# A change to a kernel

A Trainium2 kernel in raw Bass. Each change is traced through the code before it is run; then its result is given, and at the end why.

## The inputs

The reference program's inputs, by name, type and shape:

~~~text
L0_attn_x: float32 [4, 1024, 128]
L0_attn_qkv_w: float32 [128, 16, 192]
L0_attn_qkv_b: float32 [16, 192]
L0_attn_out_w: float32 [16, 64, 128]
L0_attn_out_b: float32 [128]
L0_ffn_w_gate: int32 [384, 128]
L0_ffn_w_up: int32 [384, 128]
L0_ffn_w_down: int32 [128, 384]
L1_attn_ln_w: float32 [128]
L1_attn_ln_b: float32 [128]
L1_attn_w_slow: float32 [128, 3088]
L1_attn_w_out: float32 [1024, 128]
L1_ffn_Wg: float32 [128, 8]
L1_ffn_W1: float32 [8, 128, 256]
L1_ffn_b1: float32 [8, 256]
L1_ffn_W2: float32 [8, 256, 128]
L1_ffn_b2: float32 [8, 128]
~~~

## The kernel

This version passes the check below. Parts that the changes do not touch are left out, as marked.

~~~python
from contextlib import ExitStack
import concourse.bass as bass
from concourse import mybir
F32 = mybir.dt.float32
F32R = mybir.dt.float32r
BF16 = mybir.dt.bfloat16
I32 = mybir.dt.int32
ALU = mybir.AluOpType
ACT = mybir.ActivationFunctionType
AX = mybir.AxisListType
P = 128
E = 128
B, S = 4, 1024
ROWS = S // P
H, D = 16, 64
PAIRS = H // 2
HID = 384
NHID = HID // P
X, XH, NXB = 8, 256, 2
TOP = 2
QG = 2
GB = ROWS // QG
EPS = 1e-5
SCALE = D ** -0.5
INT_SCALE = 1.0 / 127.0
MASKED = -0.7 * 3.4028234663852886e38
COLUMNS = 2 * H + X * NXB + 2
CREDIT = 1
SCORES = 2 * ROWS
FLIPS = GB + 2 * GB
def flips_before(qb):
    return qb if qb < GB else GB + 2 * (qb - GB)
def block_kernel(nc, x, qkv_w, qkv_b, out_w, out_b, w_gate, w_up, w_down, ln_w, ln_b, w_slow, w_out,
                 Wg, W1, b1, W2, b2, out):
    top = ExitStack()
    with top:
        def sem(name):
            return top.enter_context(nc.semaphore(name))
        def sbuf(name, shape, dt=F32, where=top):
            return where.enter_context(nc.sbuf_tensor(name, shape, dt))
        def psum(name, shape, dt=F32):
            return top.enter_context(nc.psum_tensor(name, shape, dt))
# ... lines 43 to 62 left out
def layer0(nc, sem, sbuf, kept, x, qkv_w, qkv_b, out_w, out_b, w_gate, w_up, w_down, ln_w, ln_b, w_slow, w_out, Wg, b1, b2, late):
# ... lines 64 to 67 left out
    with ctx:
        def sb(name, shape, dt=F32):
            return sbuf(name, shape, dt, ctx)
        ident_bf = sb("ident_bf", [P, P], BF16)
        mask = sb("mask", [P, P], BF16)
# ... lines 73 to 130 left out
        def group(qb):
            return qb // GB, (GB if qb < GB else 0)
        def columns_of(qb):
            half = 512 * (qb % 2) if qb < GB else 0
            return slice(half, half + P * (qb + 1))
        with nc.Block() as block:
            @block.sync
            def _(sp):
# ... lines 139 to 147 left out
                sp.dma_start(stage[2 * H:2 * H + X * NXB, :], b1.rearrange("x (j p) -> (x j) p", p=P)).then_inc(stage_loaded, 16)
                sp.dma_start(stage[COLUMNS - 2:COLUMNS - 1, :], ln_w.unsqueeze(0)).then_inc(stage_loaded, 16)
                sp.dma_start(stage[COLUMNS - 1:COLUMNS, :], ln_b.unsqueeze(0)).then_inc(stage_loaded, 16)
                sp.dma_start(outb_bc[:], out_b.unsqueeze(0).broadcast_to([P, E])).then_inc(small_loaded, 16)
                sp.dma_start(bv_bc[:].rearrange("p (h d) -> p h d", h=H),
                             qkv_b[:, 2 * D:3 * D].unsqueeze(0).broadcast_to([P, H, D])).then_inc(small_loaded, 16)
                with sp.Fori(0, B) as b:
                    with sp.Fori(0, PAIRS) as n:
# ... lines 156 to 161 left out
            def _(pool):
# ... lines 163 to 181 left out
                for c in range(3):
                    pool.dma_start(slow_sb[:, c, :].rearrange("p (h d) -> p h d", h=H),
                                   slow_v[:, :, c * D:(c + 1) * D]).then_inc(late_loaded, 16)
                pool.dma_start(beta_w[:].unsqueeze(2), slow_v[:, :, 3 * D:3 * D + 1],
                               allow_slow_non_contiguous=True).then_inc(late_loaded, 16)
                pool.dma_start(wout_sb[:], w_out.rearrange("(n p) e -> p n e", p=P)).then_inc(late_loaded, 16)
                pool.dma_start(wg_sb[:], Wg).then_inc(late_loaded, 16)
                pool.dma_start(b2_sb[:], b2).then_inc(late_loaded, 16)
                with pool.Fori(0, B) as b:
# ... lines 191 to 193 left out
                    pool.tensor_tensor(xn[:], xn_all[:, bass.ds(b, 1), :, :].rearrange("p a r e -> p (a r) e"),
                                       zero[:].unsqueeze(1).broadcast_to([P, ROWS, E]), ALU.add).then_inc(xn_placed, 1)
                    pool.wait_ge(small_loaded, 32)
                    pool.tensor_tensor(x1[:, bass.ds(b, 1), :, :].rearrange("p a r e -> p (a r) e"),
                                       x1[:, bass.ds(b, 1), :, :].rearrange("p a r e -> p (a r) e"),
                                       outb_bc[:].unsqueeze(1).broadcast_to([P, ROWS, E]), ALU.add).then_inc(xob_ready, 1)
                    with pool.Fori(0, PAIRS) as n:
                        pool.wait_ge(pair_loaded, 80 * (b * PAIRS + n + 1))
# ... lines 202 to 205 left out
            def _(act):
# ... lines 207 to 209 left out
                def keep_part(it, n, h, c):
                    act.wait_ge(proj_made, 4 * it + 2 * c + h + 1)
                    act.wait_ge(bq_scaled, 1)
                    bias = (bq8, bk)[c]
                    act.activation((q_st, k_hi)[c][h][:], pair[h][:], ACT.Identity, bias=bias[:, bass.ds(2 * n + h, 1)]
                                   ).then_inc(hi_kept, 1)
                def softmax(it, qb, h):
                    i = 2 * qb + h
                    act.wait_ge(max_ready, it * SCORES + i + 1)
                    act.activation(probs[:, h, qb % 2, 0:P * (qb + 1)], pair[h][:, columns_of(qb)], ACT.Exp,
                                   bias=neg_max[:, i:i + 1], accum_out=row_sum[:, i:i + 1]).then_inc(probs_ready, 1)
                def keep_flip(it, qb, h):
                    g, key0 = group(qb)
                    lo = 0 if g == 0 else GB
                    act.wait_ge(flipped1, it * FLIPS + flips_before(qb) + (h if g else 0) + 1)
                    at = P * (qb % GB)
                    act.activation(probs_T[:, h, key0 + lo:key0 + qb + 1, at:at + P],
                                   flip[1][:, 0:P * (qb + 1 - lo)].rearrange("p (k q) -> p k q", q=P),
                                   ACT.Copy).then_inc(flip1_kept, 1)
                def keep_recip(it, g):
                    act.wait_ge(recip_flipped, it * QG + g + 1 + CREDIT)
                    act.wait_ge(att_kept, it * QG + g + CREDIT)
                    act.activation(recip_T[:], misc[:], ACT.Copy).then_inc(recipT_kept, 1)
                def begin(it):
                    for qb in range(2):
                        for h in range(2):
                            softmax(it, qb, h)
# ... lines 237 to 264 left out
                with act.Fori(0, B) as b:
# ... lines 266 to 275 left out
                    with act.Fori(0, PAIRS - 1) as n:
                        unit(b * PAIRS + n, n, True)
                    unit(b * PAIRS + PAIRS - 1, PAIRS - 1, False)
            @block.vector
            def _(dve):
# ... lines 281 to 286 left out
                with dve.Fori(0, B) as b:
# ... lines 288 to 298 left out
                    for r in range(ROWS):
                        last = dve.tensor_scalar(xn_all[:, bass.ds(b, 1), r, :].rearrange("p a e -> p (a e)"), rows[r],
                                                 mv[:, r, 0:1], rstd[:, r:r + 1], ALU.subtract, ALU.mult)
                    last.then_inc(xn_ready, 1)
                dve.wait_ge(ints_loaded, 48)
# ... lines 304 to 313 left out
                def keep_rest(it, n, h, c):
                    dve.wait_ge(hi_kept, 4 * it + 2 * c + h + 1)
                    rows = slice(D, P) if c == 0 else slice(0, P)
                    bias = (bq8, bk)[c]
                    dve.scalar_tensor_tensor((q_st, k_lo)[c][h][rows, :], pair[h][rows, :], bias[rows, bass.ds(2 * n + h, 1)],
                                             (q_st, k_hi)[c][h][rows, :].bitcast(F32), ALU.add, ALU.subtract
                                             ).then_inc(lo_kept, 1)
                def maximum(it, qb, h):
                    i = 2 * qb + h
                    dve.wait_ge(scores_ready, it * SCORES + i + 1)
                    dve.tensor_reduce(out=neg_max[:, i:i + 1], in_=pair[h][:, columns_of(qb)], axis=AX.X,
                                      op=ALU.max, negate=True).then_inc(max_ready, 1)
                def keep_flip(it, qb, h):
                    g, key0 = group(qb)
                    hi = qb + 1 if g == 0 else GB
                    dve.wait_ge(flipped0, it * FLIPS + flips_before(qb) + (h if g else 0) + 1)
                    at = P * (qb % GB)
                    dve.tensor_copy(probs_T[:, h, key0:key0 + hi, at:at + P],
                                    flip[0][:, 0:P * hi].rearrange("p (k q) -> p k q", q=P)).then_inc(flip0_kept, 1)
                def invert(it, g):
                    dve.wait_ge(probs_ready, it * SCORES + 2 * GB * (g + 1) + CREDIT)
                    dve.wait_ge(recip_flipped, it * QG + g + CREDIT)
                    dve.reciprocal(recip[:], row_sum[:, 2 * GB * g:2 * GB * (g + 1)]).then_inc(recip_step, 1)
                    dve.wait_ge(recip_step, it * QG + g + 1)
                    dve.tensor_copy(recip_x[:], recip[:].unsqueeze(2).broadcast_to([P, 2 * GB, D])).then_inc(recip_ready, 1)
                def normalise(it, n, g):
                    dve.wait_ge(recipT_kept, it * QG + g + 1 + CREDIT)
                    dve.wait_ge(pv_ready, it * QG + g + 1)
                    dve.tensor_tensor(att_T[:, bass.ds(n, 1), 512 * g:512 * (g + 1)].rearrange("p a q -> p (a q)"),
                                      accum[:], recip_T[:], ALU.mult).then_inc(att_kept, 1)
                def begin(it, n):
                    for qb in range(2):
                        for h in range(2):
                            maximum(it, qb, h)
                    dve.wait_ge(v_made, it + 1 + CREDIT)
                    for f in range(2):
                        dve.tensor_tensor(v_sb[:, GB * f:GB * (f + 1), :], flip[f][:].rearrange("p (r d) -> p r d", r=GB),
                                          bv_bc[:, bass.ds(n * 2 * D, 2 * D)].unsqueeze(1).broadcast_to([P, GB, 2 * D]),
                                          ALU.add).then_inc(v_kept, 1)
                def unit(it, n, more):
# ... lines 354 to 360 left out
                    maximum(it, 4, 1)
                    invert(it, 0)
                    maximum(it, 5, 0)
                    normalise(it, n, 0)
# ... lines 365 to 371 left out
                    for h in range(2):
                        if more:
                            keep_rest(it + 1, n + 1, h, 0)
                        keep_flip(it, ROWS - 1, h)
                    invert(it, 1)
                    if more:
                        for h in range(2):
# ... lines 379 to 382 left out
                with dve.Fori(0, B) as b:
# ... lines 384 to 393 left out
                    with dve.Fori(0, PAIRS - 1) as n:
                        unit(b * PAIRS + n, n, True)
                    unit(b * PAIRS + PAIRS - 1, PAIRS - 1, False)
                    dve.wait_ge(xob_ready, b + 1)
                    for f in range(2):
# ... lines 399 to 402 left out
            def _(pe):
# ... lines 404 to 417 left out
                def project(it, h, c):
                    if c:
                        pe.wait_ge(lo_kept, 4 * it + h + 1)
                    for half in range(2):
                        last = pe.matmul(pair[h][:, 512 * half:512 * (half + 1)],
                                         lhsT=w_qk[:, c, h, :, :].rearrange("p c d -> p (c d)"),
                                         rhs=xnT[:, 512 * half:512 * (half + 1)], start=True, stop=True)
                    last.then_inc(proj_made, 1)
                def project_values(it):
                    for r in range(ROWS):
                        last = pe.matmul(flip[r // GB][:, P * (r % GB):P * (r % GB + 1)], lhsT=xnT[:, P * r:P * (r + 1)],
                                         rhs=w_v[:].rearrange("p h d -> p (h d)"), start=True, stop=True)
                    last.then_inc(v_made, 1)
                def score(it, qb, h):
                    if qb < 2:
                        pe.wait_ge(lo_kept, 4 * it + 2 + h + 1)
                    elif qb < GB:
                        pe.wait_ge(probs_ready, it * SCORES + 2 * (qb - 2) + h + 1 + CREDIT)
                    else:
                        pe.wait_ge(probs_ready, it * SCORES + 2 * (qb - 1) + h + 1 + CREDIT)
                    L = P * (qb + 1)
                    at = columns_of(qb).start
                    for lo in range(0, L, 512):
                        w = max(2 * P, min(512, L - lo))
                        for k, part in enumerate((k_hi, k_lo)):
                            pe.matmul(pair[h][:, at + lo:at + lo + w], lhsT=q_st[h][:, P * qb:P * (qb + 1)],
                                      rhs=part[h][:, lo:lo + w], start=k == 0, stop=k == 1 and lo + 512 < L)
                    pe.matmul(pair[h][:, at + L - P:at + L], lhsT=ident_bf[:], rhs=mask[:], start=False, stop=True
                              ).then_inc(scores_ready, 1)
                def flip_probs(it, qb, h):
                    pe.wait_ge(probs_ready, it * SCORES + 2 * qb + h + 1 + CREDIT)
                    at0 = it * FLIPS + flips_before(qb) + CREDIT
                    todo = [(h, at0, 0, qb + 1)] if qb < GB else [(0, at0 + h, 0, GB), (1, at0 + h, GB, qb + 1)]
                    for f, before, lo, hi in todo:
                        pe.wait_ge((flip0_kept, flip1_kept)[f], before)
                        for k in range(lo, hi):
                            last = pe.transpose(flip[f][:, P * (k - lo):P * (k - lo + 1)],
                                                probs[:, h, qb % 2, P * k:P * (k + 1)], ident[:])
                        last.then_inc((flipped0, flipped1)[f], 1)
                def flip_recip(it, g):
                    pe.wait_ge(recip_ready, it * QG + g + 1)
                    pe.wait_ge(recipT_kept, it * QG + g + CREDIT)
                    for qb in range(GB):
                        last = pe.transpose(misc[:, P * qb:P * (qb + 1)],
                                            recip_x[:, 2 * qb:2 * qb + 2, :].rearrange("p h d -> p (h d)"), ident[:])
                    last.then_inc(recip_flipped, 1)
                def weigh(it, g):
                    done = it * FLIPS + flips_before(GB * (g + 1)) + CREDIT
                    pe.wait_ge(flip0_kept, done)
                    pe.wait_ge(flip1_kept, done)
                    pe.wait_ge(att_kept, it * QG + g + CREDIT)
                    keys, key0 = GB * (g + 1), group(g * GB)[1]
                    for k in range(keys):
                        at = P * max(0, k - GB * g)
                        for h in range(2):
                            last = pe.matmul(accum[D * h:D * (h + 1), at:512], lhsT=v_sb[:, k, D * h:D * (h + 1)],
                                             rhs=probs_T[:, h, key0 + k, at:512], start=k == 0, stop=k == keys - 1)
                    last.then_inc(pv_ready, 1)
                def begin(it):
                    for qb in range(2):
                        for h in range(2):
                            score(it, qb, h)
                    project_values(it)
# ... lines 481 to 517 left out
                with pe.Fori(0, B) as b:
# ... lines 519 to 531 left out
                    for j in range(NHID):
                        for h, w_T in enumerate((gate_T, up_T)):
                            if j == 0:
                                pe.wait_ge(lo_kept, 4 * PAIRS * b + 2 + h + 1)
                            elif h == 0:
                                pe.wait_ge(silu_ready, b * NHID + j)
                            else:
                                pe.wait_ge(hid_kept, b * NHID + j + CREDIT)
                            for half in range(2):
                                last = pe.matmul(pair[h][:, 512 * half:512 * (half + 1)], lhsT=w_T[:, P * j:P * (j + 1)],
                                                 rhs=xnT[:, 512 * half:512 * (half + 1)], start=True, stop=True)
                            last.then_inc((gate_ready, up_ready)[h], 1)
                    pe.wait_ge(silu_ready, (b + 1) * NHID)
                    pe.wait_ge(hid_kept, (b + 1) * NHID + CREDIT)
                    begin(b * PAIRS)
                    with pe.Fori(0, PAIRS - 1) as n:
                        unit(b * PAIRS + n, True)
                    unit(b * PAIRS + PAIRS - 1, False)
                    pe.wait_ge(outw_loaded, 16)
                    pe.wait_ge(att_kept, (b + 1) * PAIRS * QG + CREDIT)
                    for r in range(ROWS):
                        dst = flip[r // GB][:, P * (r % GB):P * (r % GB + 1)]
                        for n2 in range(PAIRS):
                            pe.matmul(dst, lhsT=att_T[:, n2, P * r:P * (r + 1)], rhs=outw_sb[:, n2, :], start=n2 == 0, stop=False)
                        for j in range(NHID):
                            last = pe.matmul(dst, lhsT=hid_T[:, j, P * r:P * (r + 1)], rhs=down_T[:, P * j:P * (j + 1)],
                                             start=False, stop=j == NHID - 1)
                        if r % GB == GB - 1:
                            last.then_inc(branch_ready, 1)
def layer1(nc, sem, sbuf, kept, W1, W2, late, out):
# ... lines 562 to 564 left out
    HD = H * D
    PARTS = 3 * B
    XS = X // B
    PRODS = 2 * B - 1
    SUMS = B - 1
    STEPS = SUMS * (SUMS + 1) // 2 - SUMS
    HALVES = 2 * B
    ctx = ExitStack()
    with ctx:
        def sb(name, shape, dt=F32):
            return sbuf(name, shape, dt, ctx)
        w1_sb = sb("w1_sb", [P, X, XH])
        w2_sb = sb("w2_sb", [P, X, NXB, E])
# ... lines 578 to 584 left out
        h_T = sb("h_T", [P, B * P])
        small = sb("small", [P, B * (H + X)])
        sig = sb("sig", [P, 2, B * H])
        beta = sb("beta", [P, B, H])
        gate = sb("gate", [P, B, X])
        stat4 = sb("stat4", [P, 4, B])
        above = sb("above", [P, B, X, X])
        equal = sb("equal", [P, B, X, X])
# ... lines 593 to 606 left out
        U = sb("U", [P, B, B, H])
        tmp = sb("tmp", [P, B, B, H])
        M = sb("M", [P, B, H])
# ... lines 610 to 612 left out
        earlier_step, earlier_made = sem("earlier_step"), sem("earlier_made")
        u_cleared, norm_step, gate_step, row_step = sem("u_cleared"), sem("norm_step"), sem("gate_step"), sem("row_step")
        inv_step, varn_step = sem("inv_step"), sem("varn_step")
        varn_ready, rstdn_ready, varh_ready, rstdh_ready = sem("varn_ready"), sem("rstdn_ready"), sem("varh_ready"), sem("rstdh_ready")
        nrm_ready, hat_ready, resid_ready = sem("nrm_ready"), sem("hat_ready"), sem("resid_ready")
        nrm_flipped, hat_flipped, nrmT_kept, hT_kept = sem("nrm_flipped"), sem("hat_flipped"), sem("nrmT_kept"), sem("hT_kept")
        small_made, small_kept, beta_low, beta_exp = sem("small_made"), sem("small_kept"), sem("beta_low"), sem("beta_exp")
        logit_ready, gate_exp = sem("logit_ready"), sem("gate_exp_l1")
        score_ready, score_flipped, scoreT_kept = sem("score_ready"), sem("score_flipped"), sem("scoreT_kept")
        part_ready, low_ready, e_ready = sem("part_ready"), sem("low_ready"), sem("e_ready")
# ... lines 623 to 629 left out
        out_v = out.rearrange("s (t p) e -> t p s e", p=P)
        def heads(ap):
            return ap.rearrange("p (h d) -> p h d", h=H)
        def rows_of(t):
            return x1[:, :, bass.ds(t, 1), :].rearrange("p s a e -> p s (a e)")
        def row_of(t, s):
            return x1[:, s, bass.ds(t, 1), :].rearrange("p a e -> p (a e)")
        def tiles(engine, body):
            body(0, True, False)
            with engine.Fori(1, ROWS - 1) as t:
                body(t, False, False)
            body(ROWS - 1, False, True)
        with nc.Block() as block:
            @block.sync
            def _(sp):
                sp.dma_start(w1_sb[:], W1.rearrange("x e h -> e x h")).then_inc(experts_loaded, 16)
                sp.dma_start(w2_sb[:], W2.rearrange("x (j p) e -> p x j e", p=P)).then_inc(experts_loaded, 16)
                with sp.Fori(0, ROWS) as t:
                    sp.wait_ge(fin_ready, t + 1)
                    sp.dma_start(out_v[t], rows_of(t)).then_inc(stored, 16)
                sp.wait_ge(stored, 16 * ROWS)
            @block.gpsimd
            def _(pool):
# ... lines 653 to 656 left out
                def deviation(t, mv, rstd, ready, step, done):
                    pool.wait_ge(ready, t + 1)
                    pool.tensor_tensor(rstd[:], mv[:, :, 1], eps[:, 0:B], ALU.add).then_inc(varn_step, 1)
                    pool.wait_ge(varn_step, 2 * t + step)
                    pool.tensor_tensor(rstd[:], rstd[:], minus_half[:, 0:B], ALU.pow).then_inc(done, 1)
                def norm_deviation(t):
                    deviation(t, mv_n, rstd_n, varn_ready, 1, rstdn_ready)
                def hat_deviation(t):
                    deviation(t, mv_h, rstd_h, varh_ready, 2, rstdh_ready)
                def residual(t):
                    pool.wait_ge(nrm_ready, t + 1)
                    pool.wait_ge(earlier_made, 1)
                    pool.tensor_tensor(rows_of(t), nrm[:], rows_of(t), ALU.add).then_inc(resid_ready, 1)
                def products(t, s, first):
                    dst = prod[s % 2]
                    pool.wait_ge(qk_kept, 2 * (B * t + s + 1))
                    if s >= 2 or not first:
                        pool.wait_ge(prod_used, B * t + s - 1)
                    if s:
                        pool.tensor_tensor(dst[:, 0:s, :], ks[:, 0:s, :],
                                           ks[:, s:s + 1, :].broadcast_to([P, s, HD]), ALU.mult).then_inc(prod_ready, 1)
                    pool.tensor_tensor(dst[:, s:2 * s + 1, :], ks[:, 0:s + 1, :],
                                       qs[:, s % 2:s % 2 + 1, :].broadcast_to([P, s + 1, HD]), ALU.mult).then_inc(prod_ready, 1)
                def sums(t, r):
                    pool.wait_ge(terms_ready, B * t + r + 1)
                    rows = terms[r % 2]
                    for k in range(1, r + 1):
                        if k > 1:
                            pool.wait_ge(sum_step, STEPS * t + (r - 1) * (r - 2) // 2 + k - 1)
                        pool.tensor_tensor(rows[:, 0, :], rows[:, 0, :], rows[:, k, :], ALU.add
                                           ).then_inc(sum_ready if k == r else sum_step, 1)
                def tile(t, first, last):
                    if not first:
                        sums(t - 1, 2)
                    products(t, 0, first)
                    if not first:
                        sums(t - 1, 3)
                    if not last:
                        norm_deviation(t + 1)
                    products(t, 1, first)
                    products(t, 2, first)
                    if not last:
                        hat_deviation(t + 1)
                    sums(t, 1)
                    products(t, 3, first)
                    if not last:
                        residual(t + 1)
                norm_deviation(0)
# ... lines 705 to 710 left out
            def _(act):
                def begin(t):
                    act.wait_ge(nrm_flipped, t + 1)
                    act.activation(nrm_T[:], flip[0][:], ACT.Copy).then_inc(nrmT_kept, 1)
                    act.wait_ge(hat_flipped, t + 1)
                    act.activation(h_T[:], flip[1][:], ACT.Identity, bias=lnb_col, scale=lnw_col).then_inc(hT_kept, 1)
                    act.wait_ge(small_made, t + 1)
                    act.activation(small[:], flip[0][:, 0:B * (H + X)], ACT.Copy).then_inc(small_kept, 1)
                    act.wait_ge(small_kept, t + 1)
                    act.activation(sig[:, 0, :], small[:, 0:B * H], ACT.Relu, scale=-1.0).then_inc(beta_low, 1)
                    act.activation(sig[:, 1, :], small[:, 0:B * H], ACT.Abs).then_inc(beta_low, 1)
                    act.wait_ge(beta_low, 2 * t + 2)
                    act.activation(sig[:], sig[:], ACT.Exp, scale=-1.0).then_inc(beta_exp, 1)
                def gates(t):
                    act.wait_ge(logit_ready, t + 1)
                    act.activation(gate[:], gate[:], ACT.Exp).then_inc(gate_exp, 1)
                def exps(t, s, first):
                    for k in range(2):
                        act.wait_ge(part_ready, PARTS * t + 3 * s + k + 1)
                        if s or not first:
                            act.wait_ge(qk_kept, 2 * (B * t + s - 1) + k + 1)
                        act.activation(e_buf[:, k, :], pair[(3 * s + k) % 2][:], ACT.Relu, scale=-1.0).then_inc(low_ready, 1)
                        act.wait_ge(low_ready, 2 * (B * t + s) + k + 1)
                        act.activation(e_buf[:, k, :], e_buf[:, k, :], ACT.Exp, scale=-1.0).then_inc(e_ready, 1)
                def keep_values(t, s, first):
                    act.wait_ge(part_ready, PARTS * t + 3 * s + 3)
                    if s == 1 and not first:
                        act.wait_ge(terms_ready, B * t)
                    act.activation(vs[:, s, :] if s else v_next[:], pair[(3 * s + 2) % 2][:], ACT.Copy).then_inc(vs_kept, 1)
                    if s == 1:
                        act.wait_ge(vs_kept, B * t + 1)
                        act.activation(vs[:, 0, :], v_next[:], ACT.Copy).then_inc(v0_placed, 1)
                def relus(t, e, first):
                    for j in range(NXB):
                        act.wait_ge(hid_ready, X * NXB * t + NXB * e + j + 1)
                        if e >= 2 or not first:
                            act.wait_ge(y_ready, X * t + e - 1)
                        act.activation(hid[:, e % 2, j, :], flip[j][:], ACT.Relu,
                                       bias=b1_col[:, NXB * e + j:NXB * e + j + 1]).then_inc(hid_kept, 1)
                def keep_out(t, r):
                    for j in range(2):
                        act.wait_ge(out_flipped, HALVES * t + 2 * r + j + 1)
                        act.activation(outs_T[:, PAIRS // 2 * j:PAIRS // 2 * (j + 1), :].rearrange("p n q -> p (n q)"),
                                       flip[j][:], ACT.Copy).then_inc(outT_kept, 1)
                def keep_scores(t, first):
                    act.wait_ge(score_flipped, t + 1)
                    if not first:
                        act.wait_ge(attn_ready, t)
                    act.activation(score_T[:], flip[1][0:X, :], ACT.Copy).then_inc(scoreT_kept, 1)
                def tile(t, first, last):
                    for s in range(B):
                        keep_values(t, s, first)
                        if s < B - 1:
                            exps(t, s + 1, first)
                            relus(t, XS * (s + 1), first)
                        if s == 2:
                            keep_scores(t, first)
                        if s >= 2:
                            keep_out(t, s - 2)
                        elif not first:
                            keep_out(t - 1, s + 2)
                        if s < B - 1:
                            relus(t, XS * (s + 1) + 1, first)
                    if not last:
                        begin(t + 1)
                        exps(t + 1, 0, False)
                        for e in range(XS):
                            relus(t + 1, e, False)
                        gates(t + 1)
                begin(0)
                exps(0, 0, True)
                for e in range(XS):
                    relus(0, e, True)
                gates(0)
                tiles(act, tile)
                for r in range(2, B):
                    keep_out(ROWS - 1, r)
            @block.vector
            def _(dve):
                dve.memset(U[:], 0.0).then_inc(u_cleared, 1)
                dve.wait_ge(u_cleared, 1)
                def links(done, steps, t, total, before):
                    count = [0]
                    def link(op):
                        op.then_inc(done, 1)
                        count[0] += 1
                        assert count[0] <= steps
                        dve.wait_ge(done, total * t + before + count[0])
                    return link
                def statistics(src, mv, step, ready, t):
                    for s in range(B):
                        last = dve.bn_stats(stats1[:, s, :], src(s))
                    last.then_inc(norm_step, 1)
                    dve.wait_ge(norm_step, 2 * t + step)
                    dve.memset(eps[:, 0:B], EPS)
                    for s in range(B):
                        last = dve.bn_aggr(mv[:, s, :], stats1[:, s, :])
                    last.then_inc(ready, 1)
                def normalise(src, dst, mv, rstd, rstd_ready, done, t):
                    dve.wait_ge(rstd_ready, t + 1)
                    for s in range(B):
                        last = dve.tensor_scalar(dst[:, s, :], src(s), mv[:, s, 0:1], rstd[:, s:s + 1],
                                                 ALU.subtract, ALU.mult)
                    last.then_inc(done, 1)
                def norm_statistics(t):
                    statistics(lambda s: row_of(t, s), mv_n, 1, varn_ready, t)
                def norm(t):
                    normalise(lambda s: row_of(t, s), nrm, mv_n, rstd_n, rstdn_ready, nrm_ready, t)
                    dve.wait_ge(nrm_ready, t + 1)
                    statistics(lambda s: nrm[:, s, :], mv_h, 2, varh_ready, t)
                def norm_of_norm(t):
                    normalise(lambda s: nrm[:, s, :], hat, mv_h, rstd_h, rstdh_ready, hat_ready, t)
                def gates(t):
                    link = links(gate_step, GATES, t, GATES, 0)
                    mx, total, top_sum, inv = (stat4[:, k, :] for k in range(4))
                    def over(ap):
                        return ap.unsqueeze(2).broadcast_to([P, B, X])
                    logits = small[:, B * H:B * (H + X)].rearrange("p (s x) -> p s x", s=B)
                    dve.wait_ge(small_kept, t + 1)
                    link(dve.tensor_reduce(out=mx, in_=logits, axis=AX.X, op=ALU.max))
                    dve.tensor_tensor(gate[:], logits, over(mx), ALU.subtract).then_inc(logit_ready, 1)
                    dve.wait_ge(beta_exp, t + 1)
                    link(dve.tensor_scalar(sig[:, 1, :], sig[:, 1, :], 1.0, None, ALU.add))
                    link(dve.reciprocal(sig[:, 1, :], sig[:, 1, :]))
                    link(dve.tensor_tensor(beta[:].rearrange("p s h -> p (s h)"), sig[:, 0, :], sig[:, 1, :], ALU.mult))
                    dve.wait_ge(gate_exp, t + 1)
                    link(dve.tensor_reduce(out=total, in_=gate[:], axis=AX.X, op=ALU.add))
                    link(dve.reciprocal(inv, total))
                    link(dve.tensor_tensor(gate[:], gate[:], over(inv), ALU.mult))
                    mine = gate[:].unsqueeze(3).broadcast_to([P, B, X, X])
                    other = gate[:].unsqueeze(2).broadcast_to([P, B, X, X])
                    dve.tensor_tensor(above[:], other, mine, ALU.is_gt)
                    link(dve.tensor_tensor(equal[:], other, mine, ALU.is_equal))
                    dve.wait_ge(earlier_made, 1)
                    link(dve.tensor_tensor(equal[:], equal[:], earlier[:].unsqueeze(1).broadcast_to([P, B, X, X]), ALU.mult))
                    link(dve.tensor_tensor(above[:], above[:], equal[:], ALU.add))
                    link(dve.tensor_reduce(out=rank[:], in_=above[:], axis=AX.X, op=ALU.add))
                    link(dve.scalar_tensor_tensor(rank[:], rank[:], float(TOP), gate[:], ALU.is_lt, ALU.mult))
                    link(dve.tensor_reduce(out=top_sum, in_=rank[:], axis=AX.X, op=ALU.add))
                    link(dve.reciprocal(inv, top_sum))
                    dve.tensor_tensor(score[:], rank[:], over(inv), ALU.mult).then_inc(score_ready, 1)
                    dve.wait_ge(score_ready, t + 1)
                def keep(t, s, first):
                    for k, dst in enumerate((qs[:, s % 2, :], ks[:, s, :])):
                        if s == 0 and k == 1 and not first:
                            dve.wait_ge(prod_ready, PRODS * t)
                        dve.wait_ge(e_ready, 2 * (B * t + s) + k + 1)
                        dve.scalar_tensor_tensor(dst, pair[(3 * s + k) % 2][:], 0.0, e_buf[:, k, :],
                                                 ALU.max, ALU.add).then_inc(qk_kept, 1)
                def invert(t, s):
                    base = 3 * (B * t + s)
                    dve.wait_ge(qk_kept, 2 * (B * t + s + 1))
                    dve.tensor_reduce(out=inv_qk[:, s, 0, :], in_=heads(qs[:, s % 2, :]), axis=AX.X, op=ALU.add)
                    dve.tensor_reduce(out=inv_qk[:, s, 1, :], in_=heads(ks[:, s, :]), axis=AX.X, op=ALU.add).then_inc(inv_step, 1)
                    dve.wait_ge(inv_step, base + 1)
                    dve.reciprocal(inv_qk[:, s, :, :], inv_qk[:, s, :, :]).then_inc(inv_step, 1)
                    dve.wait_ge(inv_step, base + 2)
                    dve.tensor_tensor(U[:, s, s, :], inv_qk[:, s, 1, :], beta[:, s, :], ALU.mult).then_inc(inv_step, 1)
                    dve.wait_ge(inv_step, base + 3)
                    dve.scalar_tensor_tensor(decay[:, s, :], inv_qk[:, s, 1, :], -1.0, U[:, s, s, :], ALU.mult, ALU.mult)
                def gather(t, e):
                    dve.wait_ge(y_ready, X * t + e + 1)
                    if e == 0:
                        dve.wait_ge(resid_ready, t + 1)
                    for s in range(B):
                        last = dve.scalar_tensor_tensor(row_of(t, s), accum[:, P * s:P * (s + 1)], score[:, s, e:e + 1],
                                                        row_of(t, s), ALU.mult, ALU.add)
                    last.then_inc(y_kept, 1)
                def sum_products(t, r):
                    src = prod[r % 2]
                    dve.wait_ge(prod_ready, PRODS * t + 2 * r + 1)
                    if r:
                        dve.tensor_reduce(out=kk[:, 0:r, :], in_=src[:, 0:r, :].rearrange("p s (h d) -> p s h d", h=H),
                                          axis=AX.X, op=ALU.add)
                    dve.tensor_reduce(out=qk[:, 0:r + 1, :], in_=src[:, r:2 * r + 1, :].rearrange("p s (h d) -> p s h d", h=H),
                                      axis=AX.X, op=ALU.add).then_inc(prod_used, 1)
                def mixing(t, r):
                    link = links(row_step, LINKS[r], t, sum(LINKS), sum(LINKS[:r]))
                    dve.wait_ge(prod_used, B * t + r + 1)
                    if r:
                        link(dve.tensor_tensor(tmp[:, 0:r, 0:r, :], U[:, 0:r, 0:r, :],
                                               kk[:, 0:r, :].unsqueeze(2).broadcast_to([P, r, r, H]), ALU.mult))
                        if r > 1:
                            link(dve.tensor_reduce(out=U[:, r, 0:r, :], in_=tmp[:, 0:r, 0:r, :].rearrange("p s u h -> p u h s"),
                                                   axis=AX.X, op=ALU.add))
                        link(dve.tensor_tensor(U[:, r, 0:r, :], U[:, r, 0:r, :] if r > 1 else tmp[:, 0, 0:1, :],
                                               decay[:, r:r + 1, :].broadcast_to([P, r, H]), ALU.mult))
                    n = r + 1
                    link(dve.tensor_tensor(tmp[:, 0:n, 0:n, :], U[:, 0:n, 0:n, :],
                                           qk[:, 0:n, :].unsqueeze(2).broadcast_to([P, n, n, H]), ALU.mult))
                    if r:
                        link(dve.tensor_reduce(out=M[:, 0:n, :], in_=tmp[:, 0:n, 0:n, :].rearrange("p s u h -> p u h s"),
                                               axis=AX.X, op=ALU.add))
                    link(dve.tensor_tensor(M[:, 0:n, :], M[:, 0:n, :] if r else tmp[:, 0, 0:1, :],
                                           inv_qk[:, r, 0:1, :].broadcast_to([P, n, H]), ALU.mult))
                def row(t, r, first):
                    n = r + 1
                    dve.wait_ge(v0_placed, t + 1)
                    dve.wait_ge(vs_kept, B * t + max(n, 2))
                    if r >= 2 or not first:
                        dve.wait_ge(out_flipped, HALVES * t + 2 * (r - 1))
                    dve.tensor_tensor(terms[r % 2][:, 0:n, :].rearrange("p s (h d) -> p (s h) d", h=H),
                                      vs[:, 0:n, :].rearrange("p s (h d) -> p (s h) d", h=H),
                                      M[:, 0:n, :].rearrange("p s h -> p (s h)").unsqueeze(2).broadcast_to([P, n * H, D]),
                                      ALU.mult).then_inc(terms_ready, 1)
                def finish(t):
                    dve.wait_ge(y_kept, X * (t + 1))
                    dve.wait_ge(attn_ready, t + 1)
                    dve.tensor_tensor(rows_of(t), misc[:].rearrange("p (s e) -> p s e", s=B), rows_of(t), ALU.add
                                      ).then_inc(fin_ready, 1)
                def tile(t, first, last):
                    for s in range(B):
                        keep(t, s, first)
                        gather(t, XS * s)
                        if s == 0 and not first:
                            sum_products(t - 1, B - 1)
                            gather(t, 1)
                            mixing(t - 1, B - 1)
                            row(t - 1, B - 1, False)
                        if s == 2 and not first:
                            finish(t - 1)
                        if s == 3 and not last:
                            norm_of_norm(t + 1)
                        invert(t, s)
                        if s == 1 and not last:
                            norm_statistics(t + 1)
                        if s:
                            sum_products(t, s - 1)
                        if s or first:
                            gather(t, XS * s + 1)
                        if s == 2 and not last:
                            norm(t + 1)
                        if s:
                            mixing(t, s - 1)
                            row(t, s - 1, first)
                    if not last:
                        gates(t + 1)
                GATES, LINKS = 14, (2, 5, 6, 6)
                norm_statistics(0)
                norm(0)
                norm_of_norm(0)
                gates(0)
                tiles(dve, tile)
                sum_products(ROWS - 1, B - 1)
                mixing(ROWS - 1, B - 1)
                row(ROWS - 1, B - 1, False)
                finish(ROWS - 1)
            @block.tensor
            def _(pe):
                pe.wait_ge(late_loaded, 16 * 7)
                pe.wait_ge(experts_loaded, 32)
                def begin(t, very_first):
                    pe.wait_ge(nrm_ready, t + 1)
                    if not very_first:
                        pe.wait_ge(outT_kept, HALVES * (t - 1) + 3)
                    for s in range(B):
                        last = pe.transpose(flip[0][:, P * s:P * (s + 1)], nrm[:, s, :], ident[:])
                    last.then_inc(nrm_flipped, 1)
                    pe.wait_ge(hat_ready, t + 1)
                    if not very_first:
                        pe.wait_ge(outT_kept, HALVES * (t - 1) + 4)
                    for s in range(B):
                        last = pe.transpose(flip[1][:, P * s:P * (s + 1)], hat[:, s, :], ident[:])
                    last.then_inc(hat_flipped, 1)
                    pe.wait_ge(nrmT_kept, t + 1)
                    for s in range(B):
                        pe.matmul(flip[0][:, B * H + X * s:B * H + X * (s + 1)], lhsT=nrm_T[:, P * s:P * (s + 1)], rhs=wg_sb[:],
                                  start=True, stop=True)
                    pe.wait_ge(hT_kept, t + 1)
                    for s in range(B):
                        last = pe.matmul(flip[0][:, H * s:H * (s + 1)], lhsT=h_T[:, P * s:P * (s + 1)], rhs=beta_w[:],
                                         start=True, stop=True)
                    last.then_inc(small_made, 1)
                def project(t, s, c, first):
                    n = 3 * s + c
                    if c == 2:
                        pe.wait_ge(qk_kept, 2 * (B * t + s) + 1)
                    elif c == 1 and (s or not first):
                        pe.wait_ge(vs_kept, B * t + s)
                    elif c == 0 and (s or not first):
                        pe.wait_ge(qk_kept, 2 * (B * t + s))
                    for half in range(2):
                        last = pe.matmul(pair[n % 2][:, 512 * half:512 * (half + 1)], lhsT=h_T[:, P * s:P * (s + 1)],
                                         rhs=slow_sb[:, c, 512 * half:512 * (half + 1)], start=True, stop=True)
                    last.then_inc(part_ready, 1)
                def hidden(t, e, first):
                    for j in range(NXB):
                        if e == 0:
                            pe.wait_ge((small_kept, hT_kept)[j], t + 1)
                        elif e % XS and (e > 3 * XS or (e > XS and not first)):
                            pe.wait_ge(outT_kept, HALVES * t + 2 * (e // XS - 3) + j + 1)
                        else:
                            pe.wait_ge(hid_kept, X * NXB * t + NXB * (e - 1) + j + 1)
                        pe.matmul(flip[j][:], lhsT=w1_sb[:, e, P * j:P * (j + 1)], rhs=nrm_T[:], start=True,
                                  stop=True).then_inc(hid_ready, 1)
                def expert(t, e, first):
                    pe.wait_ge(hid_kept, X * NXB * t + NXB * (e + 1))
                    if e or not first:
                        pe.wait_ge(y_kept, X * t + e)
                    for s in range(B):
                        for j in range(NXB):
                            last = pe.matmul(accum[:, P * s:P * (s + 1)], lhsT=hid[:, e % 2, j, P * s:P * (s + 1)],
                                             rhs=w2_sb[:, e, j, :], start=j == 0, stop=j == NXB - 1)
                    last.then_inc(y_ready, 1)
                def flip_scores(t):
                    pe.wait_ge(score_ready, t + 1)
                    pe.wait_ge(hid_kept, NXB * (X * t + 3 * XS + 1))
                    for s in range(B):
                        last = pe.transpose(flip[1][0:X, P * s:P * (s + 1)], score[:, s, :], ident[:])
                    last.then_inc(score_flipped, 1)
                def flip_out(t, r, now, slot):
# ... lines 1022 to 1025 left out
                    for j in range(2):
                        if now is None:
                            pe.wait_ge(outT_kept, HALVES * t + 2 * (r - 1) + j + 1)
                        elif r == 0 and j == 1:
                            pe.wait_ge(scoreT_kept, t + 1)
                        else:
# ... lines 1032 to 1036 left out
                def join(t, r, first):
                    if r == 0:
                        pe.wait_ge(scoreT_kept, t + 1)
                        if not first:
                            pe.wait_ge(fin_ready, t)
                    dst = misc[:, P * r:P * (r + 1)]
                    pe.matmul(dst, lhsT=score_T[:, P * r:P * (r + 1)], rhs=b2_sb[:], start=True, stop=False)
                    pe.wait_ge(outT_kept, HALVES * t + 2 * (r + 1))
                    for n in range(PAIRS):
                        last = pe.matmul(dst, lhsT=outs_T[:, n, :], rhs=wout_sb[:, n, :], start=False, stop=n == PAIRS - 1)
                    if r == B - 1:
                        last.then_inc(attn_ready, 1)
                def start(t, first):
                    for c in range(2):
                        project(t, 0, c, first)
                    for e in range(XS):
                        hidden(t, e, first)
                    expert(t, 0, first)
                def tile(t, first, last):
                    for s in range(B):
                        project(t, s, 2, first)
                        if s < B - 1:
                            for c in range(2):
                                project(t, s + 1, c, first)
                        expert(t, XS * s + 1, first)
                        if s < B - 1:
                            hidden(t, XS * (s + 1), first)
                        if s == 2:
                            flip_scores(t)
                        if s >= 2:
                            flip_out(t, s - 2, t, s)
                        elif not first:
                            flip_out(t - 1, s + 2, t, s)
                        if s < B - 1:
                            hidden(t, XS * (s + 1) + 1, first)
                        if s >= 2:
                            join(t, s - 2, first)
                        elif not first:
                            join(t - 1, s + 2, False)
                        if s < B - 1:
                            expert(t, XS * (s + 1), first)
                    if not last:
                        begin(t + 1, False)
                        start(t + 1, False)
                begin(0, True)
                start(0, True)
                tiles(pe, tile)
                for r in range(2, B):
                    flip_out(ROWS - 1, r, None, None)
                    join(ROWS - 1, r, False)
_INS = ['L0_attn_x', 'L0_attn_qkv_w', 'L0_attn_qkv_b', 'L0_attn_out_w', 'L0_attn_out_b', 'L0_ffn_w_gate', 'L0_ffn_w_up',
        'L0_ffn_w_down', 'L1_attn_ln_w', 'L1_attn_ln_b', 'L1_attn_w_slow', 'L1_attn_w_out', 'L1_ffn_Wg', 'L1_ffn_W1',
        'L1_ffn_b1', 'L1_ffn_W2', 'L1_ffn_b2']
def kernel(**inputs):
    import numpy as np
    import concourse.bacc as bacc
    from concourse.bass_utils import run_bass_kernel_spmd
    nc = bacc.Bacc("TRN2", target_bir_lowering=False, num_devices=1)
    arrays, args = {}, []
    for name in _INS:
        a = np.ascontiguousarray(inputs[name])
        arrays[f"in_{name}"] = a
        args.append(nc.dram_tensor(f"in_{name}", a.shape, mybir.dt.from_np(a.dtype), kind="ExternalInput").ap())
    out = nc.dram_tensor("out_0", (B, S, E), F32, kind="ExternalOutput").ap()
    block_kernel(nc, *args, out)
    r = run_bass_kernel_spmd(nc, [arrays], core_ids=[0])
    return r.results[0]["out_0"]
~~~

## The check

Each version is built for the chip and then run in the instruction-level simulator with its race detector on. The run must end, and the outputs must be finite and agree with the reference within bounds. A version can fail by a data race, a semaphore race, a deadlock, NaN or inf, wrong values, a read of memory that it has not written, or a refusal by the build. The simulator fills memory that was never written with NaN and refuses most reads of bytes that still belong to an earlier tile.

## Change 1, to the kernel above

~~~diff
--- before.py
+++ after.py
@@ -820,19 +820,23 @@
                     statistics(lambda s: nrm[:, s, :], mv_h, 2, varh_ready, t)
                 def norm_of_norm(t):
                     normalise(lambda s: nrm[:, s, :], hat, mv_h, rstd_h, rstdh_ready, hat_ready, t)
-                def gates(t):
-                    link = links(gate_step, GATES, t, GATES, 0)
-                    mx, total, top_sum, inv = (stat4[:, k, :] for k in range(4))
-                    def over(ap):
-                        return ap.unsqueeze(2).broadcast_to([P, B, X])
-                    logits = small[:, B * H:B * (H + X)].rearrange("p (s x) -> p s x", s=B)
+                GATES, LINKS = 14, (2, 5, 6, 6)
+                def over(ap):
+                    return ap.unsqueeze(2).broadcast_to([P, B, X])
+                def logits(t):
+                    link = links(gate_step, 4, t, GATES, 0)
+                    mx = stat4[:, 0, :]
+                    z = small[:, B * H:B * (H + X)].rearrange("p (s x) -> p s x", s=B)
                     dve.wait_ge(small_kept, t + 1)
-                    link(dve.tensor_reduce(out=mx, in_=logits, axis=AX.X, op=ALU.max))
-                    dve.tensor_tensor(gate[:], logits, over(mx), ALU.subtract).then_inc(logit_ready, 1)
+                    link(dve.tensor_reduce(out=mx, in_=z, axis=AX.X, op=ALU.max))
+                    dve.tensor_tensor(gate[:], z, over(mx), ALU.subtract).then_inc(logit_ready, 1)
                     dve.wait_ge(beta_exp, t + 1)
                     link(dve.tensor_scalar(sig[:, 1, :], sig[:, 1, :], 1.0, None, ALU.add))
                     link(dve.reciprocal(sig[:, 1, :], sig[:, 1, :]))
                     link(dve.tensor_tensor(beta[:].rearrange("p s h -> p (s h)"), sig[:, 0, :], sig[:, 1, :], ALU.mult))
+                def gates(t):
+                    link = links(gate_step, GATES - 4, t, GATES, 4)
+                    total, top_sum, inv = (stat4[:, k, :] for k in range(1, 4))
                     dve.wait_ge(gate_exp, t + 1)
                     link(dve.tensor_reduce(out=total, in_=gate[:], axis=AX.X, op=ALU.add))
                     link(dve.reciprocal(inv, total))
@@ -920,7 +924,8 @@
                                       ).then_inc(fin_ready, 1)
                 def tile(t, first, last):
                     for s in range(B):
-                        keep(t, s, first)
+                        if s:
+                            keep(t, s, first)
                         gather(t, XS * s)
                         if s == 0 and not first:
                             sum_products(t - 1, B - 1)
@@ -931,7 +936,10 @@
                             finish(t - 1)
                         if s == 3 and not last:
                             norm_of_norm(t + 1)
-                        invert(t, s)
+                        if (s == 0 and first) or (s == 1 and not first):
+                            invert(t, 0)
+                        if s:
+                            invert(t, s)
                         if s == 1 and not last:
                             norm_statistics(t + 1)
                         if s:
@@ -944,11 +952,14 @@
                             mixing(t, s - 1)
                             row(t, s - 1, first)
                     if not last:
+                        logits(t + 1)
+                        keep(t + 1, 0, False)
                         gates(t + 1)
-                GATES, LINKS = 14, (2, 5, 6, 6)
                 norm_statistics(0)
                 norm(0)
                 norm_of_norm(0)
+                logits(0)
+                keep(0, 0, True)
                 gates(0)
                 tiles(dve, tile)
                 sum_products(ROWS - 1, B - 1)
~~~

### Trace

1. The hunks, in order.
- Hunk 1: `GATES, LINKS` and `over` move up. `gates` splits into `logits(t)` (`small`, `gate`, `sig`, `beta`, `stat4[:,0]`, `gate_step`, `logit_ready`) and a shorter `gates(t)` (`stat4[:,1..3]`, `gate_step` offset 4).
- Hunk 2: `keep(t, s, first)` runs in `tile` only for s≥1.
- Hunk 3: `invert(t, 0)` runs at s=0 in the first tile and at s=1 in the others. It touches `inv_qk`, `U[:,0,0]`, `decay[:,0]`, `inv_step`.
- Hunk 4: `keep(t + 1, 0, False)` sits between `logits(t + 1)` and `gates(t + 1)`. `keep(0, 0, True)` sits between the two before the loop. It touches `pair[0]`, `pair[1]`, `e_buf`, `qs[:,0]`, `ks[:,0]`, `qk_kept`.

2. Do the link counts still add up? `logits` links the max, the add of 1.0, the reciprocal and the `beta` product, which is 4, and `links(gate_step, 4, t, GATES, 0)` allows 4. `gates` links total, inv, gate product, equal, equal product, above, rank, rank product, top_sum, inv, which is 10 = `GATES - 4`. At t=0 the waits run 1..4, then 5..14. At t=3 they run 43..46, then 47..56. Each wait equals the number of `gate_step` increments issued by then. The asserts hold and the count closes.

3. Are the names and slices the same? `mx = stat4[:, 0, :]`, and `range(1, 4)` yields three slices for `total, top_sum, inv`, at the old positions 1, 2, 3. `LINKS` is bound before `mixing` is called. The old local `logits` is now `z`, and nothing in `gates` uses it. No undefined name results.

4. Is `keep` performed once per (t, s), in the order `qk_kept` needs? First trip: `keep(0,0)` gives 1, 2; tile 0 gives 3..8; `keep(1,0)` at its end gives 9, 10; tile 1 gives 11..16. The last tile has `last` true and keeps only s=1..3, since tile 6 has kept (7,0). The total is 64 with no repeats, and the values match the formula 2·(B·t+s)+k+1.

5. Can DVE now wait for something that only its own later work releases? `keep(t+1,0)` waits on `e_ready` 8(t+1)+1 and +2, made by `exps(t + 1, 0, False)`. ACT runs it after `begin(t + 1)` and before the relus and `gates(t + 1)`.
`exps` needs `part_ready` from PE `start(t+1)`, whose c=0 projection waits `qk_kept` 8(t+1) (from `keep(t,3)`, already issued) and whose c=1 projection waits `vs_kept` 4(t+1), from ACT `keep_values(t,3)` at s=3.
PE reaches `start` after `begin(t+1)`, which wants `nrm_ready`, `hat_ready`, and `outT_kept` 8t+3 and 8t+4. DVE issues the norms at s=2 and s=3. The kept outputs are `keep_out(t,1)` at ACT s=3, which rests on row(t,1), issued at DVE s=2. `flip_out` is partly left out, but its call place is printed and it precedes `begin`. None of these needs `gates(t+1)`.

6. The second wait of `keep(t+1,0)` is `prod_ready` 7(t+1), now reached one tile end earlier. Can the pool reach `products(t,3)`? Its order is `hat_deviation(t+1)` (needs `varh_ready`, from norm at s=2), `sums(t,1)` (needs `terms_ready` 4t+2, from row(t,1) at s=2), then `products(t,3)`, which needs `qk_kept` 8t+8 (`keep(t,3)`) and `prod_used` 4t+2 (`sum_products(t,1)` at s=2). For t=0 these are 8 and 2. All were issued by DVE before the new wait. The products number 1+2+2+2=7 = PRODS, so 7(t+1) is met by this tile's products alone. No cycle forms here.

7. The first-tile version: `keep(0,0,True)` waits `e_ready` 1 and 2. ACT does `begin(0)`, `exps(0,0,True)`, and PE does `begin(0)`, `start(0)` with no `qk_kept` wait because `first` is true. Apart from its waits on ACT's own results, `begin` on ACT waits only on flips and `small_made`. DVE then runs `gates(0)`, whose `gate_exp` comes after relus(0,1). Those relus need hidden results, and PE issues them in `start` without any DVE event. The prologue drains.

8. Is `qs[:,0]` overwritten while still being read? Its last outside reader is pool `products(t,2)`, with qs index 2%2=0. DVE waited `prod_ready` 7t+5 in `sum_products(t,2)` at s=3, and the counts 1, 3, 5 place 5 at the end of `products(t,2)`. That wait precedes the new `keep`. The DVE reader `invert(t,2)` had its reduces followed by an `inv_step` wait. For `ks[:,0]`, the reader `products(t,3)` closes at 7(t+1). Both overwrites are ordered.

9. Does an earlier `qk_kept` let another engine run too far? PE `project(t+1,0,2)` writes `pair[0]` after 8(t+1)+1, meaning keep k=0 has read it; ACT's read of `pair[0]` preceded that through `e_ready`. ACT `exps(t+1,1)` overwrites `e_buf[:,k]` after 8(t+1)+k+1, the same read. Pool `products(t+1,0)` writes `prod[0]` after `prod_used` 4(t+1)-1, so `sum_products(t,2)` is done with it. `sum_products(t,3)` reads `prod[1]`, whose next writer waits `prod_used` 4(t+1). None relied on `gates` having run.

10. Could the moved PSUM reads collide on a bank? The Trainium skill's PSUM page says two engines on one bank and quadrant at once is an error, even for two reads. Keep k=0 reads `pair[0]` while ACT may read `pair[1]`; each is 1024 fp32, two whole banks, so they are disjoint. Keep k=1 reads `pair[1]` only after the second `e_ready`, when ACT has left it. The next write of `pair[1]`, `project(t+1,1,0)`, waits `qk_kept` 8(t+1)+2. No bank is shared.

11. Does `invert(t,0)` at s=1 still have its inputs? At s=1 `keep(t,1)` writes `qs[:,1]` and `ks[:,1]`, leaving index 0 intact until `keep(t,2)`. `beta` comes from `logits(t)`, link-waited, and is next written at the end of tile t, after `invert(t,3)`. `inv_step` goes 12t+1..3 and then 12t+4..6 for s=1, in order.

12. Is any reader of its outputs ahead of it? `inv_qk[:,0]` and `U[:,0,0]` are first read by `mixing(t,0)`, later in s=1 after `sum_products(t,0)` and the `prod_used` 4t+1 wait. `mixing(t-1,3)` reads the old `U` at s=0, still before `invert(t,0)` overwrites it. `decay[:,0]` has no reader, since `mixing` takes `decay[:, r:r+1]` only for r≥1. `decay[:,1]` is read in `mixing(t,1)` after the `prod_used` wait on a later DVE result. In tile 0, `invert(0,0)` runs at s=0. Each tile inverts all four.

13. Does the block between `logits` and `gates` break the gate data? `keep` touches neither `gate`, `sig` nor `stat4`. `gates` still opens with `gate_exp` t+1 and ends with the `score_ready` wait, so `gather` reads a finished `score`. The old `score` was read by PE `flip_scores(t)` before `begin(t+1)` made the small product that `small_kept` reports. That order is intact, and the operands of all moved instructions are unchanged.

14. Weighing: no fault was found. The riskiest new access is the early write of `ks[:,0]` by `keep(t + 1, 0, False)`, closed by `dve.wait_ge(prod_ready, PRODS * t)` evaluated at t+1. Its possible cycle is cut by step 6. The forecast is that the version passes, with the left-out part of `flip_out` as the small remaining doubt.

Verdict before the run: it passes the check (chance of passing: 91 in 100).

### Result

The version passed the check.

## Why change 1 passed

A near version deadlocked:

~~~text
DeadlockException: Deadlock detected!
simulate(): machine quiescent with 40 timeline(s) still parked — deadlock:
  core 0 I-2145: parked on SemWait { wait: SyncWait { sync_type: semaphore, id: 160, ant_name: Some("varn_ready"), wait_mode: sem_ge_reg, wait_value: None, wait_reg: Some("Pool_tmp_2142") }, receive_overhead_ns: 35 }
  core 0 I-2531: parked on SemWait { wait: SyncWait { sync_type: semaphore, id: 180, ant_name: Some("part_ready"), wait_mode: sem_ge_reg, wait_value: None, wait_reg: Some("Activation_tmp_2528") }, receive_overhead_ns: 8 }
[cut]
~~~

From that version to this one:

~~~diff
--- before.py
+++ after.py
@@ -937,10 +937,8 @@
                         if s == 3 and not last:
                             norm_of_norm(t + 1)
+                        if (s == 0 and first) or (s == 1 and not first):
+                            invert(t, 0)
                         if s:
                             invert(t, s)
-                        elif first:
-                            invert(t, 0)
-                        if s == 1 and not first:
-                            invert(t, 0)
                         if s == 1 and not last:
                             norm_statistics(t + 1)
~~~

The place most easily broken is the postponed first inversion. `invert` uses absolute counts: `base = 3 * (B * t + s)` and `dve.wait_ge(inv_step, base + 1)`, so the calls must run in order of s.

In a tile that is not the first, `if (s == 0 and first) or (s == 1 and not first): invert(t, 0)` now stands ahead of `if s: invert(t, s)`. In tile 1, `inv_step` enters at 12. `invert(1, 0)` raises it to 15, and `invert(1, 1)` then waits for 16, 17 and 18, each met by its own increment.

The near version ran `invert(1, 1)` first. Its first increment makes 13, while DVE waits for 16. The missing increments come later on the same queue, so DVE stops.

The printed message fits, though the DVE line is cut and the register values are not shown. Pool waits on `varn_ready`, likely for 3, because `norm_statistics(2)` follows the inversions. PE then likely stops in `expert(1, 4)`, which wants `y_kept` 12 and has 11. ACT is parked on `part_ready`, likely for 21 in `keep_values(1, 2)`, with 20 made. The deciding rule, absolute counts on one queue, comes from the code.

On a chip. No chip run of this version is shown, and a pass in the simulator leaves that open.

The trace in hindsight. The forecast was right. Step 11 decided it: "`inv_step` goes 12t+1..3 and then 12t+4..6 for s=1, in order". It recounts for t=1 as 13..15 and then 16..18. It did not say that the opposite order would stop DVE, and step 14 ranked the early `ks[:,0]` write as riskiest instead. Steps 5 and 6 recount: `outT_kept` 8t+3 and 8t+4, `prod_used` 4t+2, and seven `prod_ready` increments a tile. Step 5 leans on the partly left-out `flip_out`; the pass settles that doubt, and the possible cycle of step 6, in the simulator.

To carry over. When a call whose semaphore waits are absolute counts is moved within one engine's program, recount the semaphore at every call in the new issue order, in the first tile and in a later one.
